# A change to a kernel

A Trainium2 kernel in raw Bass. Each change is traced through the code before it is run; then its result is given, and at the end why.

## The inputs

The reference program's inputs, by name, type and shape:

~~~text
x: float32 [32, 64, 256]
cond_1024: float32 [32, 256]
mask_BxS_ik0: int32 [32, 64]
L0_cond_norm_w: float32 [256]
L0_cond_scale_w: float32 [256, 256]
L0_cond_scale_b: float32 [256]
L0_cond_shift_w: float32 [256, 256]
L0_cond_shift_b: float32 [256]
L0_cond_qkv_w: float32 [768, 256]
L0_cond_proj_w: float32 [256, 256]
L0_cond_proj_b: float32 [256]
L0_cond_mlp_w1: float32 [2048, 256]
L0_cond_mlp_b1: float32 [2048]
L0_cond_mlp_w2: float32 [256, 1024]
L0_cond_mlp_b2: float32 [256]
~~~

## The kernel

This version passes the check below. Parts that the changes do not touch are left out, as marked.

~~~python
from contextlib import ExitStack
import concourse.bass as bass
# ... lines 3 to 10 stand in the diff
AX_X = mybir.AxisListType.X
P = 128
BATCH, SEQ, C = 32, 64, 256
HEADS = 16
D = C // HEADS
F = 4 * C
TILES = 4
GTOK = TILES * P
GROUPS = BATCH * SEQ // GTOK
BT = P // SEQ
BG = TILES * BT
NT = GROUPS * TILES
CK = C // P
HC = HEADS // CK
FJ = F // P
PAIRS = HEADS // 2
SCALE = float(D) ** -0.5
EPS = 1e-6
# ... lines 29 to 46 stand in the diff
        def sb(name, shape, dt=F32):
            return ctx.enter_context(nc.sbuf_tensor(name, shape, dt))
        def ps(name, shape):
            return ctx.enter_context(nc.psum_tensor(name, shape, F32))
        def sem(name):
            return ctx.enter_context(nc.semaphore(name))
# ... lines 53 to 58 stand in the diff
        ident = sb("ident", [P, P])
        head_rows = sb("head_rows", [P, HC])
# ... lines 61 to 65 left out
        mask_add = sb("mask_add", [P, NT, SEQ])
# ... lines 67 to 70 left out
        x_res = sb("x_res", [P, TILES, C])
# ... lines 72 to 74 left out
        x1 = sb("x1", [P, TILES, C])
# ... lines 76 to 79 left out
        y = sb("y", [P, TILES, C])
        h_full = sb("h_full", [P, CK, GTOK])
        h1_hi = sb("h1_hi", [P, CK, GTOK], F32R)
        h1_lo = sb("h1_lo", [P, CK, GTOK], F32R)
        h2_hi = sb("h2_hi", [P, CK, GTOK], F32R)
        h2_lo = sb("h2_lo", [P, CK, GTOK], F32R)
        q_t = sb("q_t", [P, CK, GTOK])
        k_t = sb("k_t", [P, CK, GTOK])
# ... lines 88 to 102 stand in the diff
        g_lo = sb("g_lo", [P, FJ, GTOK], F32R)
        gate_tanh = w_raw[:, :, 0:GTOK]
        cond_tanh = y[:, 0, 0:CK * BATCH].rearrange("p (k b) -> p k b", k=CK)
        table_warm = y[:, 1, 0:1]
        mask_raw = s_sb[:, 0, :].bitcast(I32).rearrange("p (n k) -> p n k", k=SEQ)
        mod_sb = s_sb[:, 1, :].rearrange("p (s k n) -> p s k n", s=2, k=CK)
        ps_s = ps("ps_s", [P, 2, 512])
        ps_p = ps("ps_p", [P, 2, 512])
# ... lines 111 to 121 stand in the diff
        w_loaded = [sem("w_loaded_even"), sem("w_loaded_odd")]
        w_hi_done = sem("w_hi_done")
        w_lo_dve, w_lo_pool = sem("w_lo_dve"), sem("w_lo_pool")
        ident_ready, consts_ready = sem("ident_ready"), sem("consts_ready")
        vdiag_ready, mask_step, mod_step = sem("vdiag_ready"), sem("mask_step"), sem("mod_step")
        cond_silu, mod_done, heads_ready = sem("cond_silu"), sem("mod_done"), sem("heads_ready")
        half_b1_ready, cond_tanh_done = sem("half_b1_ready"), sem("cond_tanh_done")
        x_loaded, x_squared, x_powed = sem("x_loaded"), sem("x_squared"), sem("x_powed")
        x_inverted, x_normed, x_biased = sem("x_inverted"), sem("x_normed"), sem("x_biased")
        xt_done, h1_scaled, h1_full = sem("xt_done"), sem("h1_scaled"), sem("h1_full")
        h1_hi_done, h1_lo_done = sem("h1_hi_done"), sem("h1_lo_done")
        k_done, k_copied, q_done, q_copied = sem("k_done"), sem("k_copied"), sem("q_done"), sem("q_copied")
# ... lines 134 to 144 stand in the diff
        x1t_done, h2_scaled, h2_full = sem("x1t_done"), sem("h2_scaled"), sem("h2_full")
        h2_hi_done, h2_lo_done = sem("h2_hi_done"), sem("h2_lo_done")
        gate_done, up_done, gate_read = sem("gate_done"), sem("up_done"), sem("gate_read")
        up_read, g_done, g_hi_done = sem("up_read"), sem("g_done"), sem("g_hi_done")
        g_lo_even, g_lo_odd = sem("g_lo_even"), sem("g_lo_odd")
        down_done = sem("down_done")
        ps_m_read = sem("ps_m_read")
        y_free = sem("y_free")
        block = ctx.enter_context(nc.Block())
        is0 = lambda g: isinstance(g, int) and g == 0
# ... lines 155 to 165 left out
        def v_bank(g, t):
            return ps_m[:, t % 2, 0:C] if is0(g) else ps_p[:, 0, 0:C]
        @block.sync
        def _(sp):
            def load_x(g):
                if not is0(g):
                    sp.wait_ge(x_normed, TILES * g)
                    sp.wait_ge(x_biased, TILES * g)
                src = x_v[g] if isinstance(g, int) else x_v[bass.ds(g, 1)].rearrange("a p t c -> (a p) t c")
                sp.dma_start(x_in[:], src).then_inc(x_loaded, 16)
# ... lines 176 to 182 stand in the diff
            load_w(1)
            sp.dma_start(proj_b[:], rows[0:1, :].broadcast_to([P, C])).then_inc(rows_loaded, 16)
            for b in range(BT):
# ... lines 186 to 191 stand in the diff
            for s in range(4, W_CHUNKS):
                load_w(s)
            def store_y(g):
                for t in range(TILES):
                    n = TILES * g + t
                    sp.wait_ge(ps_m_read, n + 2)
                    dst = out_v[n] if isinstance(n, int) else out_v[bass.ds(n, 1)].rearrange("a p c -> (a p) c")
                    sp.dma_start(dst, y[:, t, :]).then_inc(y_free, 16)
# ... lines 200 to 204 left out
            sp.wait_ge(y_free, 16 * NT + 16)
        @block.tensor
        def _(pe):
            def product(dst, lhs, rhs, lhs_at, rhs_at, n):
                for k in range(n):
                    for a, b in PARTS:
                        last = pe.matmul(dst, lhs[a][:, k, lhs_at], rhs[b][:, k, rhs_at],
                                         start=(k == 0 and (a, b) == PARTS[0]),
                                         stop=(k == n - 1 and (a, b) == PARTS[-1]))
                return last
            def keep_warm(n, bank=ps_c):
                for _ in range(n):
                    pe.matmul(bank[:, 1, 3 * P:4 * P], ident[:], ident[:], start=True, stop=True)
            def modulation():
                pe.wait_ge(cond_silu, 1)
                pe.wait_ge(mod_loaded, 16)
                for s in range(2):
# ... lines 222 to 225 left out
                                             start=(k == 0), stop=(k == CK - 1))
# ... lines 227 to 235 stand in the diff
                        last = pe.transpose(bank[:, c, t * P:(t + 1) * P], x_nrm[:, t, c * P:(c + 1) * P], ident[:])
                        if t == TILES - 1:
                            last.then_inc(xt_done, 1)
            def k_proj(g, chunks=range(CK)):
                pe.wait_ge(h1_lo_done, CK * g + CK)
                for c in chunks:
                    if not is0(g):
# ... lines 243 to 245 left out
            def q_proj(g):
                for c in range(CK):
                    pe.wait_ge(k_copied, CK * g + c + 1)
                    product(ps_s[:, c, :], wqk, h1, slice(c * P, (c + 1) * P), slice(0, GTOK), CK)\
                        .then_inc(q_done, 1)
            def v_proj(g, t):
                n = TILES * g + t
# ... lines 253 to 266 stand in the diff
                pe.wait_ge(q_copied, CK * g + CK)
                for c in range(CK):
# ... lines 269 to 271 left out
                    for b in range(BT):
                        last = pe.matmul(ps_s[b * SEQ:(b + 1) * SEQ, c, :],
                                         q_t[:, c, t * P + b * SEQ:t * P + (b + 1) * SEQ],
                                         k_diag[:, t % 2, c, b, :], start=True, stop=True)
                    last.then_inc(s_done, 1)
            def p_transposed(g, t):
# ... lines 278 to 288 stand in the diff
                        last = pe.transpose(ps_p[:, half, j * P:(j + 1) * P], s_sb[:, t % 2, at:at + P], ident[:])
# ... lines 290 to 325 stand in the diff
                        last = pe.transpose(ps_c[:, c, t * P:(t + 1) * P], x1_nrm[:, t, c * P:(c + 1) * P], ident[:])
                    last.then_inc(x1t_done, 1)
            def mlp_gate(m, j, bank=ps_m, ahead=0):
# ... lines 329 to 335 left out
                product(bank[:, 0, :], w1, h2, slice(j * P, (j + 1) * P), slice(0, GTOK), CK).then_inc(gate_done, 1)
# ... lines 337 to 378 left out
            def stage_x(g, m, more):
                for t in range(TILES):
# ... lines 381 to 385 left out
                    p_times_v(g, t)
# ... lines 387 to 393 stand in the diff
                        mlp_gate(m, 6)
# ... lines 395 to 399 left out
            def first_group():
# ... lines 401 to 403 left out
                for t in range(TILES):
# ... lines 405 to 411 left out
                    if t == 2:
# ... lines 413 to 421 stand in the diff
                        v_proj(1, 0)
                        k_proj(1, (1,))
                    projection(0, t)
                    if t == 2:
                        pe.wait_ge(h1_scaled, 2 * CK)
                        keep_warm(4, ps_m)
# ... lines 428 to 469 left out
            wait_w_lo(pe, W_CHUNKS - 1)
            wait_w_lo(pe, W_CHUNKS - 2)
# ... lines 472 to 479 left out
        def _(act):
            act.dma_start(cond[:], cond_t).then_inc(cond_loaded, 16)
            act.dma_start(mod_sb, mod_w).then_inc(mod_loaded, 16)
            act.wait_ge(consts_ready, 2)
            act.activation(table_warm[:], exp_shift[:], ACT.Exp)
            act.wait_ge(cond_loaded, 16)
# ... lines 486 to 493 stand in the diff
                    act.wait_ge(xt_done, CK * g)
# ... lines 495 to 504 left out
            def h1_parts(g):
                if not is0(g):
                    act.wait_ge(v_done, TILES * g)
                for c in range(CK):
                    act.wait_ge(h1_full, CK * g + c + 1)
                    act.activation(h1_hi[:, c, :], h_full[:, c, :], ACT.Copy).then_inc(h1_hi_done, 1)
            def h2_parts(g):
                if not is0(g):
                    act.wait_ge(up_done, FJ * g)
                for c in range(CK):
                    act.wait_ge(h2_full, CK * g + c + 1)
                    act.activation(h2_hi[:, c, :], h_full[:, c, :], ACT.Copy).then_inc(h2_hi_done, 1)
            def k_copy(g, chunks=range(CK)):
                if not is0(g):
                    kdiag_wait(act, TILES * g - 1, CK - 1)
                for c in chunks:
                    act.wait_ge(k_done, CK * g + c + 1)
                    act.activation(k_t[:, c, :], ps_s[:, c, :], ACT.Copy).then_inc(k_copied, 1)
            def q_copy(g, chunks=range(CK)):
                if not is0(g):
                    act.wait_ge(s_done, 2 * TILES * g)
# ... lines 526 to 549 stand in the diff
                act.wait_ge(max_subtracted, n + 1)
                act.activation(s_sb[:, t % 2, :], s_sb[:, t % 2, :], ACT.Exp, bias=exp_shift[:, 0:1])\
                    .then_inc(exp_done, 1)
            def p_first(g, t):
# ... lines 554 to 569 stand in the diff
                if not is0(g):
                    act.wait_ge(x1t_done, CK * g)
                act.activation(x1_nrm[:, t, :], x1[:, t, :], ACT.Square, scale=1.0 / 16.0,
# ... lines 573 to 586 left out
            def g_first(m, j):
                n = FJ * m + j
                act.wait_ge(g_done, n + 1)
                act.activation(g_hi[:, j, :], gate[:, j % 2, :], ACT.Copy).then_inc(g_hi_done, 1)
            def stage_x(g, m, more):
                for t in range(TILES):
# ... lines 593 to 596 left out
                    if t > 0:
# ... lines 598 to 613 stand in the diff
                        x_squares(g + 1)
                    if t + 1 < TILES:
                        exps(g, t + 1)
                    g_first(m, 2 * t + 1)
# ... lines 618 to 659 stand in the diff
                    h1_parts(g + 1)
# ... lines 661 to 663 left out
                    k_copy(g + 1)
# ... lines 665 to 674 stand in the diff
            w_split_hi(1)
# ... lines 676 to 685 stand in the diff
            first_group()
# ... lines 687 to 699 left out
        def _(pool):
            pool.memset(ident[:], 0.0).then_inc(ident_ready, 1)
# ... lines 702 to 711 left out
            def x_bias(g):
                pool.wait_ge(x_loaded, 16 * g + 16)
                if not is0(g):
                    pool.wait_ge(x1_done, TILES * g)
                for t in range(TILES):
                    pool.tensor_tensor(x_res[:, t, :], x_in[:, t, :], proj_b[:], ALU.add).then_inc(x_biased, 1)
            def k_diagonal(g, t, chunks=range(CK)):
                n = TILES * g + t
                for c in chunks:
                    if not isinstance(n, int) or n >= 2:
                        pool.wait_ge(s_done, 2 * n - 3 + c)
                    dst = k_diag[:, t % 2, c].rearrange("p b (h k) -> p b h k", h=HC)
                    src = k_t[:, c, t * P:(t + 1) * P].rearrange("p (b k) -> p b k", b=BT)\
# ... lines 725 to 727 left out
                    pool.tensor_tensor(dst, src, of_head, ALU.mult).then_inc(kdiag_built, 1)
            def subtract_max(g, t):
# ... lines 730 to 732 left out
                pool.tensor_tensor(s_v, s_v, s_max[:, t % 2, :].unsqueeze(2).broadcast_to([P, HEADS, SEQ]),
                                   ALU.subtract).then_inc(max_subtracted, 1)
# ... lines 735 to 741 left out
            def y_bias(g, t):
                n = TILES * g + t
                pool.wait_ge(x1_done, n + 1)
                pool.wait_ge(y_free, 16 * TILES * g + 16)
                pool.tensor_tensor(y[:, t, :], x1[:, t, :], mlp_b2[:], ALU.add).then_inc(y_biased, 1)
            def g_second(m, j):
                pool.wait_ge(g_hi_done, FJ * m + j + 1)
                pool.tensor_tensor(g_lo[:, j, :], gate[:, j % 2, :], g_hi[:, j, :].bitcast(F32), ALU.subtract)\
# ... lines 750 to 757 stand in the diff
                    y_bias(m, t)
# ... lines 759 to 810 left out
            for t in range(TILES):
# ... lines 812 to 818 stand in the diff
                dve.wait_ge(mask_loaded, 16 * BT)
                dve.tensor_scalar(mask_add[:], mask_raw, 0, None, ALU.is_equal).then_inc(mask_step, 1)
                dve.wait_ge(mask_step, 2)
                dve.tensor_reduce(all_masked[:], mask_add[:], AX_X, ALU.min).then_inc(mask_step, 1)
                dve.wait_ge(mask_step, 3)
                dve.tensor_scalar(score_mul[:], all_masked[:], -SCALE, SCALE, ALU.mult, ALU.add)\
                    .then_inc(mask_step, 1)
                dve.tensor_tensor(mask_add[:], mask_add[:], all_masked[:].unsqueeze(2).broadcast_to([P, NT, SEQ]),
                                  ALU.subtract).then_inc(mask_step, 1)
                dve.wait_ge(mask_step, 5)
                dve.tensor_scalar(mask_add[:], mask_add[:], MASKED, None, ALU.mult).then_inc(mask_step, 1)
# ... lines 830 to 837 stand in the diff
                dve.scalar_tensor_tensor(out=cond[:], in0=cond_tanh[:], scalar=1.0, in1=cond[:], op0=ALU.add,
                                         op1=ALU.mult).then_inc(mod_step, 1)
                dve.wait_ge(mod_step, 1)
                dve.tensor_scalar(cond[:], cond[:], 0.5, None, ALU.mult).then_inc(cond_silu, 1)
            def modulation():
                dve.wait_ge(vec_loaded, 16)
                dve.wait_ge(mod_done, 2)
                for m in range(CK):
                    cols = slice(m * BATCH, (m + 1) * BATCH)
                    dve.tensor_scalar(scale_w[:, m, :], ps_m[:, 0, cols], vec[:, SCALE_B + m:SCALE_B + m + 1], 1.0,
                                      ALU.add, ALU.add).then_inc(mod_step, 1)
                    dve.tensor_scalar(shift[:, m, :], ps_m[:, 1, cols], vec[:, SHIFT_B + m:SHIFT_B + m + 1], None,
                                      ALU.add).then_inc(mod_step, 1)
# ... lines 851 to 853 left out
                for m in range(CK):
                    dve.tensor_scalar(scale_w[:, m, :], scale_w[:, m, :], vec[:, NORM_W + m:NORM_W + m + 1], None,
                                      ALU.mult).then_inc(ps_m_read if m == 0 else mod_step, 1)
# ... lines 857 to 881 left out
            def h1_second(g):
                adaln_second(g, h1_hi, h1_hi_done, h1_lo, h1_lo_done)
            def adaln2(g, more):
                if more:
                    dve.wait_ge(h1_lo_done, CK * (g + 2))
# ... lines 887 to 905 stand in the diff
                if isinstance(n, int) and n < 2:
                    pass
                else:
                    dve.wait_ge(pt_done, 2 * n - 2)
                for c in range(CK):
                    dve.wait_ge(s_done, 2 * n + c + 1)
                    dve.scalar_tensor_tensor(out=heads(s_sb[:, t % 2, c * 512:(c + 1) * 512]),
                                             in0=heads(ps_s[:, c, :]), scalar=score_mul[:, bass.ds(n, 1)],
                                             in1=mask_add[:, bass.ds(n, 1), :].broadcast_to([P, HC, SEQ]),
                                             op0=ALU.mult, op1=ALU.add).then_inc(s_masked, 1)
# ... lines 916 to 919 left out
            def p_second(g, t):
# ... lines 921 to 959 stand in the diff
                dve.wait_ge(x_powed, g + 1)
                dve.tensor_scalar(x_inv[:], x_pow[:], 1.0 / EPS, None, ALU.min).then_inc(x_inverted, 1)
            def x1_clamp(g, t):
                n = TILES * g + t
                if not is0(g):
# ... lines 965 to 968 left out
            def gate_up(m, j, bank=ps_m):
# ... lines 970 to 972 left out
                dve.scalar_tensor_tensor(out=gate[:, j % 2, :], in0=bank[:, 1, :],
                                         scalar=vec[:, MLP_B1 + FJ + j:MLP_B1 + FJ + j + 1], in1=gate[:, j % 2, :],
                                         op0=ALU.add, op1=ALU.mult).then_inc(up_read, 1)
            def gated(m, j):
                n = FJ * m + j
                dve.wait_ge(up_read, n + 1)
                dve.scalar_tensor_tensor(out=gate[:, j % 2, :], in0=gate_tanh[:, j % 2, :], scalar=1.0,
                                         in1=gate[:, j % 2, :], op0=ALU.add, op1=ALU.mult).then_inc(g_done, 1)
            def g_second(m, j):
                dve.wait_ge(g_hi_done, FJ * m + j + 1)
                dve.tensor_tensor(g_lo[:, j, :], gate[:, j % 2, :], g_hi[:, j, :].bitcast(F32), ALU.subtract)\
                    .then_inc((g_lo_even, g_lo_odd)[j % 2], 1)
            def y_add(m, t, bank=None):
# ... lines 986 to 988 left out
                dve.tensor_tensor(y[:, t, :], ps_m[:, t % 2, 0:C] if bank is None else bank, y[:, t, :], ALU.add).then_inc(ps_m_read, 1)
# ... lines 990 to 1003 stand in the diff
                    gate_up(m, 2 * t)
# ... lines 1005 to 1008 left out
                        gated(m, 2 * t)
# ... lines 1010 to 1051 stand in the diff
                adaln2(0, True)
# ... lines 1053 to 1059 stand in the diff
                x1_add(g, TILES - 1)
# ... lines 1061 to 1068 left out
                if not more:
                    y_add(m, 1)
# ... lines 1071 to 1091 stand in the diff
            adaln1(0)
            h1_second(0)
            masks()
            dve.wait_ge(heads_ready, 1)
            for c in range(CK):
                dve.wait_ge(k_copied, c + 1)
                dve.tensor_tensor(k_diag[:, 0, c].rearrange("p b (h k) -> p b h k", h=HC),
                                  k_t[:, c, 0:P].rearrange("p (b k) -> p b k", b=BT).unsqueeze(2)
# ... lines 1100 to 1107 stand in the diff
            dve.wait_ge(max_done, 1)
# ... lines 1109 to 1117 stand in the diff
                stage_y(g, g - 1, True)
# ... lines 1119 to 1127 left out
def kernel(x, cond_1024, mask_BxS_ik0, L0_cond_norm_w, L0_cond_scale_w, L0_cond_scale_b, L0_cond_shift_w,
# ... lines 1129 to 1133 left out
    def by_input(w):
        w = np.asarray(w)
        return w.T.reshape(-1, P, w.shape[0]).transpose(1, 0, 2).reshape(P, -1)
    def columns(v):
        return np.asarray(v).reshape(-1, P).T
    qkv = np.asarray(L0_cond_qkv_w)
    arrays = {
# ... lines 1141 to 1148 stand in the diff
        "rows": np.stack([np.asarray(L0_cond_proj_b), np.asarray(L0_cond_mlp_b2)]),
# ... lines 1150 to 1152 left out
    for name, a in arrays.items():
        arrays[name] = np.ascontiguousarray(a)
# ... lines 1155 to 1159 left out
~~~

## The check

Each version is built for the chip and then run in the instruction-level simulator with its race detector on. The run must end, and the outputs must be finite and agree with the reference within bounds. A version can fail by a data race, a semaphore race, a deadlock, NaN or inf, wrong values, a read of memory that it has not written, or a refusal by the build. The simulator fills memory that was never written with NaN and refuses most reads of bytes that still belong to an earlier tile.

## Change 1, to the kernel above

~~~diff
--- before.py
+++ after.py
@@ -3,8 +3,6 @@
 from concourse import mybir
 F32 = mybir.dt.float32
 F32R = mybir.dt.float32r
-BF16 = mybir.dt.bfloat16
-F16 = mybir.dt.float16
 I32 = mybir.dt.int32
 ALU = mybir.AluOpType
 ACT = mybir.ActivationFunctionType
@@ -29,18 +27,18 @@
 MASKED = -1.0e30
 EXP_SHIFT = 9.7
 DOWN_LAG = 3
-VW = D + 1
 WCH = 1024
 QK_AT, V_AT = 0, CK * 2 * C
-PR_AT = V_AT + CK * C
-W1_AT = PR_AT + CK * C
+W1_AT = V_AT + CK * C
 W2_AT = W1_AT + CK * 2 * F
 W_COLS = W2_AT + FJ * C
-W_CHUNKS = W_COLS // WCH
+W_STARTS = (0, WCH, *range(W1_AT, W_COLS, WCH))
+W_ENDS = W_STARTS[1:] + (W_COLS,)
+W_CHUNKS = len(W_STARTS)
 W_LO_DVE = (7,)
 SCALE_B, SHIFT_B, NORM_W, MLP_B1 = 0, CK, 2 * CK, 3 * CK
 VEC_COLS = 3 * CK + 2 * FJ
-def block_kernel(nc, x, cond_t, mask, weights, mod_w, vecs, rows, out):
+def block_kernel(nc, x, cond_t, mask, weights, proj_w, mod_w, vecs, rows, out):
     x_v = x.rearrange("(g t p) c -> g p t c", g=GROUPS, t=TILES)
     out_v = out.rearrange("(n p) c -> n p c", p=P)
     with ExitStack() as ctx:
@@ -53,6 +51,7 @@
         w_hi = sb("w_hi", [P, W_COLS], F32R)
         w_lo = sb("w_lo", [P, W_COLS], F32R)
         w_raw = sb("w_raw", [P, 2, WCH])
+        w_pr = sb("w_pr", [P, CK, C])
         vec = sb("vec", [P, VEC_COLS])
         proj_b = sb("proj_b", [P, C])
         mlp_b2 = sb("mlp_b2", [P, C])
@@ -88,15 +87,11 @@
         k_diag = sb("k_diag", [P, 2, CK, BT, HC * SEQ])
         s_sb = sb("s_sb", [P, 2, HEADS * SEQ])
         s_max = sb("s_max", [P, 2, HEADS])
-        p_hi = sb("p_hi", [P, PAIRS, P], F16)
-        p_lo = sb("p_lo", [P, PAIRS, P], F16)
-        v_part = sb("v_part", [P, 3, PAIRS, 2, D], BF16)
-        v_rest = sb("v_rest", [P, C])
-        v_diag = sb("v_diag", [P, 2, PAIRS, 3, BT, 2, VW], BF16)
-        sum_inv = sb("sum_inv", [P, 2, HC])
-        o_sb = sb("o_sb", [P, C])
-        o_hi = sb("o_hi", [P, C], F32R)
-        o_lo = sb("o_lo", [P, C], F32R)
+        p_t = sb("p_t", [P, PAIRS, P])
+        v_diag = sb("v_diag", [P, 2, PAIRS, BT, 2, D])
+        head_ones = sb("head_ones", [P, 2, D])
+        sum_inv = sb("sum_inv", [P, CK, P])
+        o_t = sb("o_t", [P, CK, P])
         gate = sb("gate", [P, 2, GTOK])
         half_b1 = sb("half_b1", [P, FJ])
         g_hi = sb("g_hi", [P, FJ, GTOK], F32R)
@@ -111,11 +106,13 @@
         ps_c = ps("ps_c", [P, 2, 512])
         ps_m = ps("ps_m", [P, 2, 512])
         wqk = [w[:, QK_AT:V_AT].rearrange("p (k n) -> p k n", k=CK) for w in (w_hi, w_lo)]
-        wv = [w[:, V_AT:PR_AT].rearrange("p (k n) -> p k n", k=CK) for w in (w_hi, w_lo)]
-        wpr = [w[:, PR_AT:W1_AT].rearrange("p (k n) -> p k n", k=CK) for w in (w_hi, w_lo)]
+        wv = [w[:, V_AT:W1_AT].rearrange("p (k n) -> p k n", k=CK) for w in (w_hi, w_lo)]
         w1 = [w[:, W1_AT:W2_AT].rearrange("p (k n) -> p k n", k=CK) for w in (w_hi, w_lo)]
         w2 = [w[:, W2_AT:W_COLS].rearrange("p (j n) -> p j n", j=FJ) for w in (w_hi, w_lo)]
-        h1, h2, o_t, g_t = (h1_hi, h1_lo), (h2_hi, h2_lo), (o_hi, o_lo), (g_hi, g_lo)
+        h1, h2, g_t = (h1_hi, h1_lo), (h2_hi, h2_lo), (g_hi, g_lo)
+        ps_o = ps_c[:, 0, 0:CK * P].rearrange("p (c q) -> p c q", c=CK)
+        ps_proj = ps_c[:, 0, CK * P:CK * P + C]
+        ps_sum = ps_c[:, 1, 0:CK * P].rearrange("p (c q) -> p c q", c=CK)
         PARTS = ((0, 0), (0, 1), (1, 0))
         vec_loaded, rows_loaded, cond_loaded = sem("vec_loaded"), sem("rows_loaded"), sem("cond_loaded")
         mask_loaded, mod_loaded = sem("mask_loaded"), sem("mod_loaded")
@@ -134,11 +131,11 @@
         kdiag_first = sem("kdiag_first")
         kdiag_built, s_done, s_masked = sem("kdiag_built"), sem("s_done"), sem("s_masked")
         max_done, max_subtracted, exp_done = sem("max_done"), sem("max_subtracted"), sem("exp_done")
-        pt_done, p_hi_done, p_lo_done = sem("pt_done"), sem("p_hi_done"), sem("p_lo_done")
-        v_done, v1_done, v_rest_done = sem("v_done"), sem("v1_done"), sem("v_rest_done")
-        v2_done, v3_done, vdiag_built = sem("v2_done"), sem("v3_done"), sem("vdiag_built")
-        pv_done, sum_inverted, o_done = sem("pv_done"), sem("sum_inverted"), sem("o_done")
-        ot_done, o_hi_done, o_lo_done = sem("ot_done"), sem("o_hi_done"), sem("o_lo_done")
+        pt_done, pt_first, pt_second = sem("pt_done"), sem("pt_first"), sem("pt_second")
+        v_done, vdiag_built = sem("v_done"), sem("vdiag_built")
+        pv_done, sum_done = sem("pv_done"), sem("sum_done")
+        sum_inverted, o_done = sem("sum_inverted"), sem("o_done")
+        pr_loaded = sem("pr_loaded")
         proj_done, x1_done = sem("proj_done"), sem("x1_done")
         x1_squared, x1_powed, x1_inverted = sem("x1_squared"), sem("x1_powed"), sem("x1_inverted")
         x1_normed, y_biased = sem("x1_normed"), sem("y_biased")
@@ -176,7 +173,8 @@
             def load_w(s):
                 if s >= 2:
                     wait_w_lo(sp, s - 2)
-                sp.dma_start(w_raw[:, s % 2, :], weights[:, s * WCH:(s + 1) * WCH]).then_inc(w_loaded[s % 2], 16)
+                at, end = W_STARTS[s], W_ENDS[s]
+                sp.dma_start(w_raw[:, s % 2, 0:end - at], weights[:, at:end]).then_inc(w_loaded[s % 2], 16)
             load_x(0)
             sp.dma_start(vec[:], vecs).then_inc(vec_loaded, 16)
             load_w(0)
@@ -186,6 +184,7 @@
                 src = mask.rearrange("(n b) k -> b n k", b=BT)[b:b + 1].broadcast_to([SEQ, NT, SEQ])
                 sp.dma_start(mask_raw[b * SEQ:(b + 1) * SEQ], src).then_inc(mask_loaded, 16)
             sp.dma_start(mlp_b2[:], rows[1:2, :].broadcast_to([P, C])).then_inc(y_free, 16)
+            sp.dma_start(w_pr[:], proj_w).then_inc(pr_loaded, 16)
             for s in range(2, 4):
                 load_w(s)
             load_x(1)
@@ -227,9 +226,10 @@
                     last.then_inc(mod_done, 1)
             def x_transposed(g, bank=ps_p):
                 if bank is ps_m:
-                    pe.wait_ge(v_rest_done, TILES)
+                    pe.wait_ge(vdiag_built, 4 * TILES)
                 elif not is0(g):
-                    pe.wait_ge(p_lo_done, 2 * TILES * g)
+                    pe.wait_ge(pt_first, TILES * g)
+                    pe.wait_ge(pt_second, TILES * g)
                 for t in range(TILES):
                     pe.wait_ge(x_normed, TILES * g + t + 1)
                     for c in range(CK):
@@ -253,14 +253,14 @@
                 if is0(g) and t < 2:
                     pe.wait_ge(ps_m_read, 1)
                 elif is0(g):
-                    pe.wait_ge(v_rest_done, t - 1)
+                    pe.wait_ge(vdiag_built, 4 * (t - 1))
                 elif t == 0:
                     pe.wait_ge(h1_scaled, CK * g + CK)
-                    pe.wait_ge(p_lo_done, 2 * TILES * g)
+                    pe.wait_ge(pt_first, TILES * g)
                 elif t == 1:
-                    pe.wait_ge(v_rest_done, n)
+                    pe.wait_ge(vdiag_built, 4 * n)
                 else:
-                    pe.wait_ge(p_lo_done, 2 * (n - 2) + 1)
+                    pe.wait_ge(pt_first, n - 1)
                 product(v_bank(g, t), h1, wv, slice(t * P, (t + 1) * P), slice(0, C), CK).then_inc(v_done, 1)
             def scores(g, t):
                 n = TILES * g + t
@@ -278,11 +278,12 @@
                 n = TILES * g + t
                 pe.wait_ge(exp_done, n + 1)
                 if not is0(g):
-                    pe.wait_ge(v_rest_done, TILES * g + min(t + 2, TILES))
+                    pe.wait_ge(vdiag_built, 4 * TILES * g + 4 * min(t + 2, TILES))
                 elif t == 0:
                     pe.wait_ge(h1_scaled, CK)
                 if t > 0:
-                    pe.wait_ge(p_lo_done, 2 * n)
+                    pe.wait_ge(pt_first, n)
+                    pe.wait_ge(pt_second, n)
                 for half in range(2):
                     for j in range(4):
                         at = (half * 4 + j) * P
@@ -290,36 +291,38 @@
                     last.then_inc(pt_done, 1)
             def p_times_v(g, t):
                 n = TILES * g + t
+                if t > 0:
+                    pe.wait_ge(sum_inverted, n)
+                elif not is0(g):
+                    pe.wait_ge(h2_scaled, CK * g)
+                for c in range(CK):
+                    pe.wait_ge((pt_first, pt_second)[c], n + 1)
+                    for j in range(4):
+                        last = pe.matmul(ps_sum[j * 2 * D:(j + 1) * 2 * D, c, :],
+                                         head_ones[:].rearrange("p h d -> p (h d)"), p_t[:, c * 4 + j, :],
+                                         start=True, stop=True)
+                last.then_inc(sum_done, 1)
                 pe.wait_ge(vdiag_built, 4 * n + 4)
                 if t > 0:
-                    pe.wait_ge(o_lo_done, n)
                     pe.wait_ge(x1_done, n)
-                elif not is0(g):
-                    pe.wait_ge(h2_scaled, CK * g)
-                for half in range(2):
-                    pe.wait_ge(p_lo_done, 2 * n + half + 1)
-                    for j in range(4):
-                        pair = half * 4 + j
-                        dst = ps_c[:, half, 0:BT * 4 * 2 * VW]\
-                            .rearrange("p (b j n) -> p b j n", b=BT, j=4)[:, :, j, :]
-                        terms = [(p_hi, 0), (p_hi, 1), (p_hi, 2), (p_lo, 0), (p_lo, 1)]
-                        for i, (part, v) in enumerate(terms):
-                            last = pe.matmul(dst, part[:, pair, :],
-                                             v_diag[:, t % 2, pair, v].rearrange("p b h n -> p b (h n)"),
-                                             start=(i == 0), stop=(i == len(terms) - 1))
+                for c in range(CK):
+                    for b in range(BT):
+                        at = slice(b * SEQ, (b + 1) * SEQ)
+                        for j in range(4):
+                            last = pe.matmul(ps_o[j * 2 * D:(j + 1) * 2 * D, c, at],
+                                             v_diag[:, t % 2, c * 4 + j, b].rearrange("p h d -> p (h d)"),
+                                             p_t[:, c * 4 + j, at], start=True, stop=True)
                 last.then_inc(pv_done, 1)
-            def o_transposed(g, t):
-                pe.wait_ge(o_done, 2 * (TILES * g + t) + 2)
-                for c in range(CK):
-                    last = pe.transpose(ps_c[:, 0, c * P:(c + 1) * P], o_sb[:, c * P:(c + 1) * P], ident[:])
-                last.then_inc(ot_done, 1)
             def projection(g, t):
-                pe.wait_ge(o_lo_done, TILES * g + t + 1)
-                o_v = [o[:, :].rearrange("p (k n) -> p k n", k=CK) for o in o_t]
-                product(ps_c[:, 1, 0:C], o_v, wpr, slice(0, P), slice(0, C), CK).then_inc(proj_done, 1)
+                n = TILES * g + t
+                pe.wait_ge(o_done, n + 1)
+                if is0(n):
+                    pe.wait_ge(pr_loaded, 16)
+                for k in range(CK):
+                    last = pe.matmul(ps_proj, o_t[:, k, :], w_pr[:, k, :], start=(k == 0), stop=(k == CK - 1))
+                last.then_inc(proj_done, 1)
             def x1_transposed(g):
                 pe.wait_ge(x1_normed, TILES * g + TILES)
-                pe.wait_ge(o_lo_done, TILES * g + TILES)
                 pe.wait_ge(x1_done, TILES * g + TILES)
                 for c in range(CK):
                     for t in range(TILES):
@@ -387,7 +390,6 @@
                     mlp_up(m, 2 * t + 1)
                     if t + 2 < TILES:
                         v_proj(g, t + 2)
-                    o_transposed(g, t)
                     if t + 2 < TILES:
                         scores(g, t + 2)
                     if t == 2:
@@ -413,9 +415,6 @@
                         keep_warm(5, ps_p)
                     if t == 3:
                         k_proj(1, (0,))
-                    o_transposed(0, t)
-                    if t == 2:
-                        keep_warm(5, ps_p)
                     if t + 1 < TILES:
                         p_transposed(0, t + 1)
                     else:
@@ -486,8 +485,8 @@
             act.activation(cond_tanh[:], cond[:], ACT.Tanh, scale=0.5).then_inc(cond_tanh_done, 1)
             def w_split_hi(s):
                 act.wait_ge(w_loaded[s % 2], 16 * (s // 2 + 1))
-                act.activation(w_hi[:, s * WCH:(s + 1) * WCH], w_raw[:, s % 2, :], ACT.Copy)\
-                    .then_inc(w_hi_done, 1)
+                at, end = W_STARTS[s], W_ENDS[s]
+                act.activation(w_hi[:, at:end], w_raw[:, s % 2, 0:end - at], ACT.Copy).then_inc(w_hi_done, 1)
             def x_squares(g):
                 act.wait_ge(x_loaded, 16 * g + 16)
                 if not is0(g):
@@ -526,24 +525,17 @@
                 for c in chunks:
                     act.wait_ge(q_done, CK * g + c + 1)
                     act.activation(q_t[:, c, :], ps_s[:, c, :], ACT.Copy).then_inc(q_copied, 1)
-            def v_first(g, t):
+            def v_placed(g, t):
                 n = TILES * g + t
                 act.wait_ge(v_done, n + 1)
-                if not is0(n):
-                    act.wait_ge(vdiag_built, 4 * n)
-                act.activation(v_part[:, 0].rearrange("p j h d -> p (j h d)"), v_bank(g, t), ACT.Copy)\
-                    .then_inc(v1_done, 1)
-            def v_placed(g, t):
-                n = TILES * g + t
-                act.wait_ge(v3_done, n + 1)
                 if isinstance(n, int) and n < 2:
                     act.wait_ge(vdiag_ready, 1)
                 else:
                     act.wait_ge(pv_done, n - 1)
                 for b in range(BT):
+                    src = v_bank(g, t)[b * SEQ:(b + 1) * SEQ].rearrange("p (j h d) -> p j h d", j=PAIRS, h=2)
                     for hp in range(2):
-                        act.activation(v_diag[hp * SEQ:(hp + 1) * SEQ, t % 2, :, :, b, hp, 0:D],
-                                       v_part[b * SEQ:(b + 1) * SEQ, :, :, hp, :].rearrange("p i j d -> p j i d"),
+                        act.activation(v_diag[hp * SEQ:(hp + 1) * SEQ, t % 2, :, b, hp, :], src[:, :, hp, :],
                                        ACT.Copy).then_inc(vdiag_built, 1)
             def exps(g, t):
                 n = TILES * g + t
@@ -554,16 +546,9 @@
                 n = TILES * g + t
                 if not is0(n):
                     act.wait_ge(pv_done, n)
-                for half in range(2):
-                    act.wait_ge(pt_done, 2 * n + half + 1)
-                    act.activation(p_hi[:, half * 4:half * 4 + 4, :].rearrange("p j q -> p (j q)"),
-                                   ps_p[:, half, :], ACT.Copy).then_inc(p_hi_done, 1)
-            def o_first(g, t):
-                n = TILES * g + t
-                act.wait_ge(ot_done, n + 1)
-                if not is0(n):
-                    act.wait_ge(proj_done, n)
-                act.activation(o_hi[:], ps_c[:, 0, 0:C], ACT.Copy).then_inc(o_hi_done, 1)
+                act.wait_ge(pt_done, 2 * n + 1)
+                act.activation(p_t[:, 0:4, :].rearrange("p j q -> p (j q)"), ps_p[:, 0, :], ACT.Copy)\
+                    .then_inc(pt_first, 1)
             def x1_squares(g, t):
                 n = TILES * g + t
                 act.wait_ge(x1_done, n + 1)
@@ -598,16 +583,10 @@
                         x1_squares(g, t - 1)
                     if more and t == 3:
                         x_norms(g + 1)
-                    if t + 1 < TILES:
-                        v_placed(g, t + 1)
                     gate_parts(m, 2 * t + 1)
-                    if t == 3:
-                        o_first(g, t)
                     g_first(m, 2 * t)
                     if t + 2 < TILES:
-                        v_first(g, t + 2)
-                    if t < TILES - 1:
-                        o_first(g, t)
+                        v_placed(g, t + 2)
                     if t == 1 or t == 3:
                         x1_norm(g, t - 1)
                     if more and t == 1:
@@ -618,42 +597,34 @@
             def first_group():
                 p_first(0, 0)
                 w_split_hi(4)
-                v_placed(0, 1)
-                v_first(0, 2)
                 exps(0, 1)
-                o_first(0, 0)
+                v_placed(0, 2)
                 p_first(0, 1)
-                v_placed(0, 2)
-                v_first(0, 3)
                 x1_squares(0, 0)
                 x_norms(1)
                 exps(0, 2)
-                o_first(0, 1)
+                v_placed(0, 3)
                 p_first(0, 2)
-                v_placed(0, 3)
                 x1_squares(0, 1)
                 x1_norm(0, 0)
                 w_split_hi(5)
                 w_split_hi(6)
                 exps(0, 3)
-                o_first(0, 2)
                 p_first(0, 3)
                 h1_parts(1)
                 x1_squares(0, 2)
                 x1_norm(0, 1)
                 w_split_hi(7)
                 k_copy(1, (0,))
-                o_first(0, 3)
-                v_first(1, 0)
+                v_placed(1, 0)
                 x1_norm(0, 2)
                 k_copy(1, (1,))
                 x1_squares(0, 3)
                 q_copy(1, (0,))
                 x1_norm(0, 3)
                 q_copy(1, (1,))
-                v_placed(1, 0)
                 h2_parts(0)
-                v_first(1, 1)
+                v_placed(1, 1)
                 exps(1, 0)
             def stage_y(g, more):
                 if more:
@@ -665,10 +636,9 @@
                 h2_parts(g)
                 if more:
                     q_copy(g + 1)
-                    v_first(g + 1, 0)
                     v_placed(g + 1, 0)
                     exps(g + 1, 0)
-                    v_first(g + 1, 1)
+                    v_placed(g + 1, 1)
             x_squares(0)
             x_norms(0)
             w_split_hi(0)
@@ -676,10 +646,9 @@
             h1_parts(0)
             w_split_hi(2)
             k_copy(0)
-            v_first(0, 0)
+            v_placed(0, 0)
             q_copy(0)
-            v_placed(0, 0)
-            v_first(0, 1)
+            v_placed(0, 1)
             w_split_hi(3)
             x_squares(1)
             exps(0, 0)
@@ -750,8 +719,9 @@
                     .then_inc(g_lo_odd, 1)
             def w_split_lo(s):
                 pool.wait_ge(w_hi_done, s + 1)
-                cols = slice(s * WCH, (s + 1) * WCH)
-                pool.tensor_tensor(w_lo[:, cols], w_raw[:, s % 2, :], w_hi[:, cols].bitcast(F32), ALU.subtract)\
+                cols = slice(W_STARTS[s], W_ENDS[s])
+                raw = w_raw[:, s % 2, 0:W_ENDS[s] - W_STARTS[s]]
+                pool.tensor_tensor(w_lo[:, cols], raw, w_hi[:, cols].bitcast(F32), ALU.subtract)\
                     .then_inc(w_lo_pool, 1)
             def stage_x(g, m, more):
                 for t in range(TILES):
@@ -812,7 +782,8 @@
                 y_bias(last, t)
         @block.vector
         def _(dve):
-            dve.memset(v_diag[:], 0.0).then_inc(mask_step, 1)
+            dve.memset(v_diag[:], 0.0)
+            dve.memset(head_ones[:], 0.0).then_inc(mask_step, 1)
             dve.wait_ge(ident_ready, 2)
             dve.wait_ge(mask_step, 1)
             def masks():
@@ -830,8 +801,9 @@
                 dve.wait_ge(mask_step, 6)
             def w_split_lo(s):
                 dve.wait_ge(w_hi_done, s + 1)
-                cols = slice(s * WCH, (s + 1) * WCH)
-                dve.tensor_tensor(w_lo[:, cols], w_raw[:, s % 2, :], w_hi[:, cols].bitcast(F32), ALU.subtract)\
+                cols = slice(W_STARTS[s], W_ENDS[s])
+                raw = w_raw[:, s % 2, 0:W_ENDS[s] - W_STARTS[s]]
+                dve.tensor_tensor(w_lo[:, cols], raw, w_hi[:, cols].bitcast(F32), ALU.subtract)\
                     .then_inc(w_lo_dve, 1)
             def cond_silu_():
                 dve.wait_ge(cond_tanh_done, 1)
@@ -887,19 +859,6 @@
                 adaln(g, ps_c, x1t_done, h2_scaled, h2_full)
             def h2_second(g):
                 adaln_second(g, h2_hi, h2_hi_done, h2_lo, h2_lo_done)
-            flat = lambda i: v_part[:, i].rearrange("p j h d -> p (j h d)")
-            def v_second(g, t):
-                n = TILES * g + t
-                dve.wait_ge(v1_done, n + 1)
-                if not is0(n):
-                    dve.wait_ge(v3_done, n)
-                dve.tensor_tensor(v_rest[:], v_bank(g, t), flat(0), ALU.subtract).then_inc(v_rest_done, 1)
-            def v_third(g, t):
-                n = TILES * g + t
-                dve.wait_ge(v_rest_done, n + 1)
-                dve.tensor_copy(flat(1), v_rest[:]).then_inc(v2_done, 1)
-                dve.wait_ge(v2_done, n + 1)
-                dve.tensor_tensor(flat(2), v_rest[:], flat(1), ALU.subtract).then_inc(v3_done, 1)
             heads = lambda ap: ap.rearrange("p (h k) -> p h k", k=SEQ)
             def scores_masked(g, t):
                 n = TILES * g + t
@@ -921,39 +880,26 @@
                 n = TILES * g + t
                 if not is0(n):
                     dve.wait_ge(pv_done, n)
-                for half in range(2):
-                    dve.wait_ge(p_hi_done, 2 * n + half + 1)
-                    js = slice(half * 4, half * 4 + 4)
-                    dve.tensor_tensor(p_lo[:, js, :].rearrange("p j q -> p (j q)"), ps_p[:, half, :],
-                                      p_hi[:, js, :].rearrange("p j q -> p (j q)"), ALU.subtract)\
-                        .then_inc(p_lo_done, 1)
+                dve.wait_ge(pt_done, 2 * n + 2)
+                dve.tensor_copy(p_t[:, 4:8, :].rearrange("p j q -> p (j q)"), ps_p[:, 1, :]).then_inc(pt_second, 1)
             def normalise_o(g, t):
                 n = TILES * g + t
+                dve.wait_ge(sum_done, n + 1)
+                if not is0(n):
+                    dve.wait_ge(o_done, n)
+                dve.reciprocal(sum_inv[:], ps_sum).then_inc(sum_inverted, 1)
                 dve.wait_ge(pv_done, n + 1)
+                dve.wait_ge(sum_inverted, n + 1)
                 if not is0(n):
-                    dve.wait_ge(ot_done, n)
-                pv = [ps_c[b * SEQ:(b + 1) * SEQ, :, b * HC * VW:(b + 1) * HC * VW]
-                      .rearrange("p c (h d) -> p c h d", d=VW) for b in range(BT)]
-                for b in range(BT):
-                    dve.reciprocal(sum_inv[b * SEQ:(b + 1) * SEQ], pv[b][:, :, :, D]).then_inc(sum_inverted, 1)
-                for b in range(BT):
-                    dve.wait_ge(sum_inverted, 2 * n + b + 1)
-                    rows_ = slice(b * SEQ, (b + 1) * SEQ)
-                    dve.tensor_tensor(o_sb[rows_, :].rearrange("p (c h d) -> p c h d", c=CK, h=HC), pv[b][:, :, :, 0:D],
-                                      sum_inv[rows_].unsqueeze(3).broadcast_to([SEQ, CK, HC, D]), ALU.mult)\
-                        .then_inc(o_done, 1)
-            def o_second(g, t):
-                n = TILES * g + t
-                dve.wait_ge(o_hi_done, n + 1)
-                dve.tensor_tensor(o_lo[:], ps_c[:, 0, 0:C], o_hi[:].bitcast(F32), ALU.subtract)\
-                    .then_inc(o_lo_done, 1)
+                    dve.wait_ge(proj_done, n)
+                dve.tensor_tensor(o_t[:], ps_o, sum_inv[:], ALU.mult).then_inc(o_done, 1)
             def x1_add(g, t):
                 n = TILES * g + t
                 dve.wait_ge(proj_done, n + 1)
                 dve.wait_ge(x_biased, n + 1)
                 if not is0(g):
                     dve.wait_ge(y_biased, n - TILES + 1)
-                dve.tensor_tensor(x1[:, t, :], ps_c[:, 1, 0:C], x_res[:, t, :], ALU.add).then_inc(x1_done, 1)
+                dve.tensor_tensor(x1[:, t, :], ps_proj, x_res[:, t, :], ALU.add).then_inc(x1_done, 1)
             def x_clamp(g):
                 if not is0(g):
                     dve.wait_ge(x_normed, TILES * g)
@@ -990,14 +936,11 @@
             def stage_x(g, m, more):
                 for t in range(TILES):
                     if 0 < t < TILES - 1:
-                        v_second(g, t + 1)
                         scores_masked(g, t + 1)
                     if t > 0:
                         x1_add(g, t - 1)
                     if 0 < t < TILES - 1:
                         scores_max(g, t + 1)
-                    if t + 1 < TILES:
-                        v_third(g, t + 1)
                     if more and t == 2:
                         x_clamp(g + 1)
                     p_second(g, t)
@@ -1010,42 +953,31 @@
                     if t > 0:
                         x1_clamp(g, t - 1)
                     gate_up(m, 2 * t + 1)
-                    o_second(g, t)
                     gated(m, 2 * t + 1)
                     g_second(m, 2 * t)
             def first_group():
                 p_second(0, 0)
                 scores_max(0, 1)
                 normalise_o(0, 0)
-                v_second(0, 2)
-                v_third(0, 2)
                 scores_masked(0, 2)
-                o_second(0, 0)
                 p_second(0, 1)
                 x1_add(0, 0)
                 x_clamp(1)
                 scores_max(0, 2)
                 normalise_o(0, 1)
-                v_second(0, 3)
-                v_third(0, 3)
                 scores_masked(0, 3)
-                o_second(0, 1)
                 x1_clamp(0, 0)
                 p_second(0, 2)
                 x1_add(0, 1)
                 scores_max(0, 3)
                 normalise_o(0, 2)
                 adaln1(1, ps_m)
-                o_second(0, 2)
                 x1_clamp(0, 1)
                 p_second(0, 3)
                 x1_add(0, 2)
                 h1_second(1)
                 normalise_o(0, 3)
-                o_second(0, 3)
                 x1_clamp(0, 2)
-                v_second(1, 0)
-                v_third(1, 0)
                 x1_add(0, 3)
                 w_split_lo(7)
                 x1_clamp(0, 3)
@@ -1053,7 +985,6 @@
                 scores_masked(1, 0)
                 scores_max(1, 0)
                 h2_second(0)
-                v_second(1, 1)
                 scores_masked(1, 1)
                 scores_max(1, 1)
             def stage_y(g, m, more):
@@ -1071,21 +1002,17 @@
                 h2_second(g)
                 y_add(m, 2)
                 if more:
-                    v_second(g + 1, 0)
-                    v_third(g + 1, 0)
                     scores_masked(g + 1, 0)
                     scores_max(g + 1, 0)
                 y_add(m, 3)
                 if more:
                     scores_masked(g + 1, 1)
-                    v_second(g + 1, 1)
                     scores_max(g + 1, 1)
             cond_silu_()
             dve.tensor_reduce(head_rows[:], ident[:].rearrange("p (h d) -> p h d", d=D), AX_X, ALU.add)\
                 .then_inc(heads_ready, 1)
             for hp in range(2):
-                for b in range(BT):
-                    last = dve.memset(v_diag[hp * SEQ:(hp + 1) * SEQ, :, :, 0, b, hp, D], 1.0)
+                last = dve.memset(head_ones[hp * SEQ:(hp + 1) * SEQ, hp, :], 1.0)
             last.then_inc(vdiag_ready, 1)
             x_clamp(0)
             modulation()
@@ -1100,8 +1027,6 @@
                                   .broadcast_to([P, BT, HC, SEQ]),
                                   head_rows[:].unsqueeze(1).unsqueeze(3).broadcast_to([P, BT, HC, SEQ]), ALU.mult)\
                     .then_inc(kdiag_first, 1)
-            v_second(0, 0)
-            v_third(0, 0)
             dve.tensor_scalar(half_b1[:], vec[:, MLP_B1:MLP_B1 + FJ], 0.5, None, ALU.mult).then_inc(half_b1_ready, 1)
             scores_masked(0, 0)
             scores_max(0, 0)
@@ -1109,9 +1034,7 @@
             dve.tensor_tensor(heads(s_sb[:, 0, :]), heads(s_sb[:, 0, :]),
                               s_max[:, 0, :].unsqueeze(2).broadcast_to([P, HEADS, SEQ]), ALU.subtract)\
                 .then_inc(max_subtracted, 1)
-            v_second(0, 1)
             scores_masked(0, 1)
-            v_third(0, 1)
             first_group()
             with dve.Fori(1, GROUPS - 1) as g:
                 stage_x(g, g - 1, True)
@@ -1141,8 +1064,8 @@
         "x": np.asarray(x).reshape(BATCH * SEQ, C),
         "cond_t": np.asarray(cond_1024).T.reshape(CK, P, BATCH).transpose(1, 0, 2),
         "mask": np.asarray(mask_BxS_ik0),
-        "weights": np.concatenate([by_input(qkv[:2 * C]), by_input(qkv[2 * C:]), by_input(L0_cond_proj_w),
-                                   by_input(L0_cond_mlp_w1), by_input(L0_cond_mlp_w2)], axis=1),
+        "weights": np.concatenate([by_input(qkv[:2 * C]), by_input(qkv[2 * C:]), by_input(L0_cond_mlp_w1), by_input(L0_cond_mlp_w2)], axis=1),
+        "proj_w": by_input(L0_cond_proj_w).reshape(P, CK, C),
         "mod_w": np.stack([by_input(L0_cond_scale_w), by_input(L0_cond_shift_w)], axis=1).reshape(P, 2, CK, C),
         "vecs": np.concatenate([columns(v) for v in (L0_cond_scale_b, L0_cond_shift_b, L0_cond_norm_w,
                                                      L0_cond_mlp_b1)], axis=1),
~~~

### Trace

1. Hunks in order.
 - BF16 and F16 names go.
 - `PR_AT` and `VW` go. Chunks now come from `W_STARTS`/`W_ENDS`. `proj_w` becomes an argument, and `w_pr` a buffer.
 - `p_hi`, `p_lo`, `v_part`, `v_rest`, `o_sb`, `o_hi`, `o_lo` go. `p_t`, an fp32 `v_diag`, `head_ones`, a new `sum_inv` and `o_t` come.
 - `ps_c` is divided: bank 0 holds `ps_o` (0:256) and `ps_proj` (256:512), bank 1 holds `ps_sum` (0:256).
 - New semaphores: `pt_first`, `pt_second`, `sum_done`, `pr_loaded`.
 - SP: chunk loads, `w_pr` load.
 - PE: waits on `vdiag_built`/`pt_first`/`pt_second`, new `p_times_v` and `projection`, no `o_transposed`, one `keep_warm` fewer.
 - ACT: `v_placed` reads PSUM directly, `p_first` copies bank 0.
 - Pool: slice bounds.
 - DVE: two opening memsets, `p_second` copies bank 1, new `normalise_o`; the v and o splits go.
 - Host: array `proj_w`.

2. Chunks. V_AT = 1024, W1_AT = 1536, W2_AT = 5632, W_COLS = 7680. Starts are 0, 1024, 1536, 2560, 3584, 4608, 5632, 6656: eight, where 8192/1024 also gave eight. Chunk 1 is 512 wide, the rest 1024. Chunks 2 to 7 hold the same w1 and w2 columns as before, so index-based waits and `W_LO_DVE = (7,)` keep their meaning. Load, hi and lo all use `0:end - at`, so no unwritten column is read.

3. Space per partition. Removed: 4096 + 1536 + 1024 + 6528 + 64 + 3072, plus 4096 from w_hi/w_lo. Added: 2048 + 4096 + 4096 + 128 + 1024 + 1024. The total shrinks.

4. Is the layout right? `p_t[:, pair, q]` has partitions (h of pair, k). `head_ones` row hp*64+k is 1 in columns hp*16..+16, so `ps_sum[j*32 + h*16 + d, c, q]` is the sum over keys of head (c*4+j, h). `v_placed` puts `v[b*64+k, j*32+hp*16+d]` at `v_diag[hp*64+k, slot, j, b, hp, d]`; the product with `p_t[:, pair, b*64:(b+1)*64]` gives feature c*128 + j*32 + h*16 + d. That is the input order of `by_input(L0_cond_proj_w).reshape(P, CK, C)`. The shapes for `projection` are lhsT [128,128] and rhs [128,256]. The values agree.

5. Operand rules. Matmul outputs start at partitions 0, 32, 64, 96 with 32 rows; the Trainium skill's TensorE tiling part lists exactly those column positions. All have K = 128, so no differing row tiles share a bank. DVE multiplies `ps_o` (PSUM) by `sum_inv` (SBUF), one PSUM tensor. ACT reads 64 partitions of PSUM from 0 or 64 and writes SBUF from 0 or 64, in fp32.

6. Accumulation bits. `ps_o` and `ps_sum` products each have start and stop True. `projection` starts at k=0, clearing bank 0's bits, then adds k=1 with nothing between. `ps_o` data stay but are already consumed through `o_done`. No partial sum is lost.

7. Does anyone read bank 1 while PE writes it? `p_times_v(n)` waits `sum_inverted, n` for t>0, after the reciprocal of tile n-1. For t=0, g>0, `h2_scaled, CK * g` covers the adaln reads. `x1_transposed` still waits `x1_done`; that follows proj_done, o_done and sum_inverted. The removed `o_lo_done` waits in `p_times_v` and `x1_transposed` guarded the removed reads of bank 0.

8. Bank 0: PV products wait `x1_done, n`, so `x1_add(n-1)` has left `ps_proj`. `projection` waits `o_done, n + 1`, so `ps_o` is read before `ps_proj` is written. While PV writes bank 0, the reciprocal reads bank 1. Closed by these two waits.

9. SBUF reuse. `p_t`: both copies wait `pv_done, n`; PE waits `pt_first` and `pt_second` at n+1. `o_t`: DVE waits `proj_done, n`. `sum_inv`: waits `o_done, n`, then `sum_inverted, n + 1` before its read. `v_diag`: tile n waits `pv_done, n - 1`, meaning tile n-2 is consumed.

10. Is `head_ones` written before PE reads it? The zero memset increments `mask_step`, DVE waits for 1, and the ones follow with `vdiag_ready` on the last. ACT waits `vdiag_ready` in `v_placed(0, 0)` before `p_first(0, 0)`, and PE waits `pt_first`. The `v_diag` memset has no increment of its own, but it precedes these on strict-FIFO VectorE, and a later memset, issued after the `mask_step` wait, carries the signal. FIFO is stated for issue; the same `last.then_inc` form closes multi-instruction writes elsewhere, which lowers the suspicion without proving it.

11. `v_bank` in group 0. `v_proj(0,2)` waits vdiag_built 4, `v_proj(0,3)` waits 8, and `x_transposed(1, ps_m)` waits 16. Four increments per tile, all from ACT, match. In group g, `v_proj(g,1)` waits 4n. For t>=2, `pt_first, n - 1` frees bank 0 from the p copy; `p_transposed(t-2)` had waited for vdiag tile t-1. In the For loop `p_transposed(g,3)` waits 16g+16, which protects the later `x_transposed(g+1)`.

12. `keep_warm(5, ps_p)` at t=2 writes bank 1 of `ps_p`; PE has by then waited `pt_second` 3 in `p_times_v(0,2)`, so the DVE copy is over. The default-bank calls lie in omitted lines.

13. Deadlock in the first group? ACT `v_placed(0,2)` needs v_done 3 and pv_done 1; `v_first(0,2)` formerly stood earlier, so that v_proj is reachable, and pv_done 1 needs only `p_first(0,0)`, `p_second(0,0)` and vdiag 4. `v_placed(0,3)` needs pv_done 2: `p_first(0,1)` precedes it, sum_inverted 1 and x1_done 1 come from tile 0. PE's vdiag 16 at t=2 is then met before ACT needs tile 2's later results. `v_placed(1,0)` needs v_done 5 after `k_proj(1,(0,))`, pt_first 4 and h1_scaled 4, all earlier. No cycle.

14. Steady loop: `v_placed(g, t+2)` needs pv_done 4g+t+1, this iteration's `p_times_v`, and `v_proj(g,t+2)`, issued before `p_transposed(t+1)`, which needs vdiag for t+3 tiles. It stands where `v_first` stood. `v_placed(g+1,1)` needs only the finished last tile. The queue advances.

15. `w_pr`: `projection` waits `pr_loaded, 16` at tile 0, and the buffer is never rewritten. Host array order matches the signature, as far as printed.

16. Weighing: no fault found. The riskiest new access is the PV write to `ps_o` beside `ps_proj` in one bank, closed by `pe.wait_ge(x1_done, n)` and `pe.wait_ge(o_done, n + 1)`. Small residual risk lies in the partition-96 outputs and the omitted PE lines. The forecast is that the version passes.

Verdict before the run: it passes the check (chance of passing: 83 in 100).

### Result

The version passed the check. It also gave the right result on a Trainium2 chip.

## Why change 1 passed

A near version failed with a data race:

~~~text
PsumBankConflict: PSUM bank conflict (core 0): DVE READ(ps_c) and the earlier PE WRITE(ps_c) both use PSUM bank 4, partitions 0-31, and nothing orders them: the earlier instruction is PE instruction #124 and engine DVE is only synchronized with PE instructions through #111.
Prior Instruction I-303 :  PE Matmult out=[dt.float32@ps_c_set+192:[[1024, 32], [1, 64]]] in=[dt.float32@p_t_set+576:[[1024, 128], [1, 64]], dt.float32@v_diag_set+288:[[1024, 128], [1, 32]]] start_tensor_calc=True stop_tensor_calc=True tile_size=(128, 32) tile_position=(0, 0) 
[cut]
~~~

From that version to this one:

~~~diff
--- before.py
+++ after.py
@@ -112,5 +112,6 @@
         h1, h2, g_t = (h1_hi, h1_lo), (h2_hi, h2_lo), (g_hi, g_lo)
         ps_o = ps_c[:, 0, 0:CK * P].rearrange("p (c q) -> p c q", c=CK)
-        ps_sum = ps_c[:, 0, CK * P:2 * CK * P].rearrange("p (c q) -> p c q", c=CK)
+        ps_proj = ps_c[:, 0, CK * P:CK * P + C]
+        ps_sum = ps_c[:, 1, 0:CK * P].rearrange("p (c q) -> p c q", c=CK)
         PARTS = ((0, 0), (0, 1), (1, 0))
         vec_loaded, rows_loaded, cond_loaded = sem("vec_loaded"), sem("rows_loaded"), sem("cond_loaded")
@@ -292,5 +293,5 @@
                 n = TILES * g + t
                 if t > 0:
-                    pe.wait_ge(o_done, n)
+                    pe.wait_ge(sum_inverted, n)
                 elif not is0(g):
                     pe.wait_ge(h2_scaled, CK * g)
@@ -303,4 +304,6 @@
                 last.then_inc(sum_done, 1)
                 pe.wait_ge(vdiag_built, 4 * n + 4)
+                if t > 0:
+                    pe.wait_ge(x1_done, n)
                 for c in range(CK):
                     for b in range(BT):
@@ -313,11 +316,9 @@
             def projection(g, t):
                 n = TILES * g + t
-                if t > 0:
-                    pe.wait_ge(x1_done, n)
                 pe.wait_ge(o_done, n + 1)
                 if is0(n):
                     pe.wait_ge(pr_loaded, 16)
                 for k in range(CK):
-                    last = pe.matmul(ps_c[:, 1, 0:C], o_t[:, k, :], w_pr[:, k, :], start=(k == 0), stop=(k == CK - 1))
+                    last = pe.matmul(ps_proj, o_t[:, k, :], w_pr[:, k, :], start=(k == 0), stop=(k == CK - 1))
                 last.then_inc(proj_done, 1)
             def x1_transposed(g):
@@ -899,5 +900,5 @@
                 if not is0(g):
                     dve.wait_ge(y_biased, n - TILES + 1)
-                dve.tensor_tensor(x1[:, t, :], ps_c[:, 1, 0:C], x_res[:, t, :], ALU.add).then_inc(x1_done, 1)
+                dve.tensor_tensor(x1[:, t, :], ps_proj, x_res[:, t, :], ALU.add).then_inc(x1_done, 1)
             def x_clamp(g):
                 if not is0(g):
~~~

The fragile place is the overlap inside one tile. For DVE's `dve.reciprocal(sum_inv[:], ps_sum)`, the only wait on this tile's PE work is `sum_done`, while PE, once past its waits, writes the PV products into `ps_o`. Nothing orders these two, so they must sit in different banks. `ps_sum = ps_c[:, 1, 0:CK * P]` against `ps_o = ps_c[:, 0, 0:CK * P]` ensures that.

In the near version `ps_sum` was `ps_c[:, 0, CK * P:2 * CK * P]`, in bank 0 with `ps_o`. The message names a DVE read of `ps_c` and PE matmul I-303, whose output offset 192 is c=1, b=1, j=0 of `ps_o`. The DVE read is not printed, but the code leaves only the reciprocal: the multiply by `sum_inv` waits `pv_done`, and in that version `x1_add` read bank 1. The counts agree: PE #124 is the 13th PV product if #111 is the last sum product. Disjoint columns do not help. The rule comes from the message, and the Trainium skill's PSUM page agrees: a collision goes by bank and 32-partition quadrant, not by address.

The move puts `ps_proj` in bank 0, so `x1_add` must finish before the next PV writes: `pe.wait_ge(x1_done, n)` now stands before them for t > 0. At t = 0 of a later group, `h2_scaled` covers it, since it follows `x1_transposed` and its `x1_done` wait. The next sums wait `sum_inverted, n` for t > 0 and `h2_scaled` at t = 0 of a later group, and `projection` waits `o_done, n + 1`.

The trace in hindsight. The forecast was right. Steps 7 and 8 decided it.

Step 8, "PV products wait `x1_done, n`": true only for t > 0; at t = 0 of a later group `h2_scaled, CK * g` protects `ps_proj`. Step 8, "Closed by these two waits", holds only for the pairs with `ps_proj` and the read of `ps_o`. Neither wait orders the reciprocal against the same tile's PV writes; that pair is safe by the separate banks, which the sentence before it in step 8 states.

Step 14, "needs only the finished last tile": `v_placed(g+1,1)` has n = 4g+5, so it waits `v_done` 4g+6 as well as `pv_done` 4g+4.

Step 12 rested on left-out lines for where `p_times_v(0,2)` stands. Step 10's doubt about the unsignalled memsets and step 16's about outputs at partition 96 ended without harm in the simulator and in the chip run.

To carry over. When a change packs several PSUM results into one tensor, list for each bank and quadrant every engine's reads and writes, and require an ordering wait or separate banks or quadrants for each pair on different engines, even at disjoint columns. Check the first tile of a group separately when the wait stands under `if t > 0`.
